# A change to a kernel

A Trainium2 kernel in raw Bass. Each change is traced through the code before it is run; then its result is given, and at the end why.

## The inputs

From the reference program:

~~~python
kernel_name = 'mk_adj_ffn_d1_adj_r2_494dba'
_drawn_inputs = setup_inputs
def setup_inputs(seed: int=0):
    np.random.seed(seed)
    _w = jnp.asarray
    def _rec_inputs():
        import jax
        import jax.numpy as jnp
        _gk = jax.random.key(seed)
        x = -0.0002928 + 1 * jax.random.normal(jax.random.fold_in(_gk, 1), (32, 256, 256), jnp.float32)
        _a = jax.random.bernoulli(jax.random.fold_in(_gk, 2), 0.0625, (32, 256, 256))
        adj = _a.astype(jnp.int32)
        return (x, adj)
    x, adj = _rec_inputs()
    def _L0_gnn_setup():
        import jax, jax.numpy as jnp
        import numpy as np
        NEG_SLOPE = 0.2
        key = jax.random.key(seed)
        k1, k2, k3, k4, k5 = jax.random.split(key, 5)
        B, N, H = (8, 512, 256)
        node_features = jax.random.normal(k1, (B, N, H), dtype=jnp.float32)
        adjacency_matrix = jax.random.randint(k2, (B, N, N), 0, 2, dtype=jnp.int32)
        scale = 1.0 / np.sqrt(2 * H)
        attn_w_src = jax.random.uniform(k3, (H,), jnp.float32, -scale, scale)
        attn_w_dst = jax.random.uniform(k4, (H,), jnp.float32, -scale, scale)
        attn_b = jax.random.uniform(k5, (1,), jnp.float32, -scale, scale)
        return {'node_features': node_features, 'adjacency_matrix': adjacency_matrix, 'attn_w_src': attn_w_src, 'attn_w_dst': attn_w_dst, 'attn_b': attn_b}
    _L0_gnn_all = _L0_gnn_setup()
    _L0_gnn_in = {k: v for k, v in _L0_gnn_all.items() if k in ('attn_w_src', 'attn_w_dst', 'attn_b')}
    del _L0_gnn_all
    def _L0_ffn_setup():
        import jax, jax.numpy as jnp
        import numpy as np
        H = 256
        FF = 4 * H
        E = 8
        K = 2
        B, S = (4, 2048)
        key = jax.random.key(seed)
        ks = jax.random.split(key, 4)
        s = 0.02
        return {'x': jax.random.normal(ks[0], (B, S, H), dtype=jnp.float32), 'Wg': jax.random.normal(ks[1], (H, E), dtype=jnp.float32) * s, 'bg': jnp.zeros((E,), dtype=jnp.float32), 'W1': jax.random.normal(ks[2], (E, H, FF), dtype=jnp.float32) * s, 'b1': jnp.zeros((E, FF), dtype=jnp.float32), 'W2': jax.random.normal(ks[3], (E, FF, H), dtype=jnp.float32) * s, 'b2': jnp.zeros((E, H), dtype=jnp.float32)}
    _L0_ffn_all = _L0_ffn_setup()
    _L0_ffn_in = {k: v for k, v in _L0_ffn_all.items() if k in ('Wg', 'bg', 'W1', 'b1', 'W2', 'b2')}
    del _L0_ffn_all
    return {'x': x, 'adj': adj, 'L0_gnn_attn_w_src': _L0_gnn_in['attn_w_src'], 'L0_gnn_attn_w_dst': _L0_gnn_in['attn_w_dst'], 'L0_gnn_attn_b': _L0_gnn_in['attn_b'], 'L0_ffn_Wg': _L0_ffn_in['Wg'], 'L0_ffn_bg': _L0_ffn_in['bg'], 'L0_ffn_W1': _L0_ffn_in['W1'], 'L0_ffn_b1': _L0_ffn_in['b1'], 'L0_ffn_W2': _L0_ffn_in['W2'], 'L0_ffn_b2': _L0_ffn_in['b2']}
def setup_inputs(seed=0):
    import zlib
    import numpy as np
    out = dict(_drawn_inputs(seed))
    spreads = {'L0_ffn_bg': (0.0, 0.1), 'L0_ffn_b1': (0.0, 0.35), 'L0_ffn_b2': (0.0, 0.1)}
    factors = {}
    for name, (base, spread) in spreads.items():
        noise = np.random.default_rng([zlib.crc32(name.encode()), seed]).standard_normal(out[name].shape)
        drawn = base * np.exp(spread * noise) if base else spread * noise
        out[name] = jnp.asarray(drawn.astype(out[name].dtype))
    for name, factor in factors.items():
        out[name] = (out[name] * factor).astype(out[name].dtype)
    return out
~~~

## The kernel

This version passes the check below. Parts that the changes do not touch are left out, as marked.

~~~python
from contextlib import ExitStack
import concourse.bass as bass
from concourse import mybir
F32 = mybir.dt.float32
F16 = mybir.dt.float16
BF16 = mybir.dt.bfloat16
I32 = mybir.dt.int32
ALU = mybir.AluOpType
ACT = mybir.ActivationFunctionType
AX = mybir.AxisListType
P = 128
GRAPHS = 32
N = 256
H = 256
E = 8
FF = 1024
RB = N // P
KT = H // P
FT = FF // P
# ... lines 20 to 23 left out
TILES = (2 * TOKENS) // TILE + E - 1
REGION = TOKENS + TILE
NULL_BASE = E * REGION
WORDS = H + 4
EPS = 1e-5
# ... lines 29 to 41 stand in the diff
        self.i = unit * m + o
    def back(self, n):
        return At(self.unit, self.m, self.o - n)
    def slot(self, n):
        return self.o % n
    def turn(self, n):
        return (self.unit // n) * self.m + self.o // n
    def within(self, n):
        return not isinstance(self.i, int) or 0 <= self.i < n
    def past(self, n):
        return not isinstance(self.i, int) or self.i >= n
def capped(value, n):
    return min(value, n) if isinstance(value, int) else value
def build_gat_moe(nc, x, adj, w_src, w_dst, attn_b, w_gate, b_gate, w1, b1, w2, b2, out):
# ... lines 56 to 62 left out
    with ctx:
        def sb(name, shape, dt):
            return ctx.enter_context(nc.sbuf_tensor(name, shape, dt))[tuple(slice(0, n) for n in shape)]
        def sem(name):
            return ctx.enter_context(nc.semaphore(name))
        ctx.enter_context(nc.allow_non_contiguous_dma(reason="a few small vectors"))
        ctx.enter_context(nc.allow_low_precision(reason="places are whole numbers below 2^24"))
        W = sb("W", [P, E * 4 * HALF], F16)
        arena_at = [4 * 4 * HALF]
        def arena(words, dt=F32):
            a = arena_at[0]
            arena_at[0] += 2 * words
            assert arena_at[0] <= E * 4 * HALF
            v = W[:, a:a + 2 * words]
            return v if dt == F16 else v.bitcast(dt)
        xb = [arena(RB * H).rearrange("p (r h) -> p r h", r=RB) for _ in range(8)]
        adjb = [arena(RB * N, I32).rearrange("p (r n) -> p r n", r=RB) for _ in range(4)]
        nf = [arena(RB * (H + 2)).rearrange("p (r h) -> p r h", r=RB) for _ in range(4)]
        nfT = [arena(KT * N).rearrange("p (k n) -> p k n", k=KT) for _ in range(2)]
        noedge = [arena(RB * N // 2, BF16).rearrange("p (r n) -> p r n", r=RB) for _ in range(2)]
        diag = [arena(RB * P).rearrange("p (j n) -> p j n", j=RB) for _ in range(2)]
# ... lines 84 to 90 stand in the diff
        row_region = sb("row_region", [P, 2 * COLS * WORDS], F32)
        rowbuf = row_region[:, :].rearrange("p (c w) -> p c w", w=WORDS)
        x2 += [sb(f"x2_{i}", [P, RB, H], F32) for i in range(2)]
# ... lines 94 to 102 left out
        yout = [sb(f"yout{i}", [P, SUB, H], F32) for i in range(2)]
        place_tok = [sb(f"place_tok{i}", [P, SUB], I32) for i in range(2)]
        place_w = [sb(f"place_w{i}", [P, SUB], F32) for i in range(2)]
# ... lines 106 to 111 stand in the diff
        minus_eye = sb("minus_eye", [P, RB, N], F32)
        rank = sb("rank", [P, COLS, E], F32)
        expert_no = sb("expert_no", [P, E + 1], F32)
        tile_no = sb("tile_no", [P, TILES], F32)
# ... lines 116 to 121 left out
        b1_rows = sb("b1_rows", [E * FT, P], F32)
        b1T = sb("b1T", [P, E * FT], F32)
# ... lines 124 to 136 stand in the diff
        rm = sb("rm", [P, RB], F32)
        ebias = [sb(f"ebias{i}", [P, 2, RB], F32) for i in range(2)]
# ... lines 139 to 144 left out
        top1 = sb("top1", [P, COLS], F32)
        top2 = sb("top2", [P, COLS], F32)
        rank1 = sb("rank1", [P, COLS], F32)
# ... lines 148 to 150 left out
        gate_w1 = sb("gate_w1", [P, COLS], F32)
# ... lines 152 to 161 left out
        past = e1_both[:, 0:TILES * (E + 1)].rearrange("p (t e) -> p t e", e=E + 1)
        tile_e = sb("tile_e", [P, TILES], F32)
        tile_rank = sb("tile_rank", [P, TILES], F32)
        tile_b = sb("tile_b", [P, TILES], F32)
# ... lines 166 to 168 left out
        bank = [ctx.enter_context(nc.psum_tensor(f"bank{i}", [P, 512], F32)) for i in range(4)]
        o_ps = ctx.enter_context(nc.psum_tensor("o_ps", [P, RB, 512], F32))
# ... lines 171 to 184 stand in the diff
        h_ps = [b[:, :].rearrange("p (f n) -> p f n", f=2) for b in h_ps]
        y_ps = [o_ps[:, i, :].rearrange("p (s h) -> p s h", s=SUB) for i in range(2)]
# ... lines 187 to 192 left out
        vconst_done = sem("vconst_done")
        trash_zeroed = sem("trash_zeroed")
        b1_turned = sem("b1_turned")
# ... lines 196 to 202 stand in the diff
        ad_ready = sem("ad_ready")
        ad_copied = sem("ad_copied")
        diag_ready = sem("diag_ready")
        mask_ready = sem("mask_ready")
# ... lines 207 to 215 stand in the diff
        xn_ready = sem("xn_ready")
# ... lines 217 to 219 left out
        logits_copied = sem("logits_copied")
# ... lines 221 to 224 left out
        place_steps = sem("place_steps")
# ... lines 226 to 242 left out
        added = sem("added")
# ... lines 244 to 257 stand in the diff
                tick(At(U, k // U, k % U))
# ... lines 259 to 273 left out
        def _(sp):
# ... lines 275 to 281 left out
            def load_adj(g):
                if g.within(GRAPHS):
                    if g.past(4):
                        sp.wait_ge(mask_ready, g.i - 3)
                    settle(sp, "sp")
                    sp.dma_start(adjb[g.slot(4)], adj_rows[bass.ds(g.i, 1)].rearrange("g p r n -> (g p) r n"))\
                        .then_inc(adj_in[g.slot(4)], 16)
            def store_x2(g):
                if g.within(GRAPHS):
                    sp.wait_ge(x2_steps, 3 * (g.i + 1))
                    settle(sp, "sp")
                    sp.dma_start(out_rows[bass.ds(g.i, 1)].rearrange("g p r h -> (g p) r h"), x2[g.slot(4)])\
                        .then_inc(x2_stored[g.slot(4)], 16)
            def load_w(q):
                if q >= 2:
                    sp.wait_ge(w_lo, q - 1)
                src = w1_rows if q % 2 == 0 else w2_rows
                sp.dma_start(stage[q % 2][:, :].rearrange("p (k f) -> p k f", k=KT if q % 2 == 0 else FT),
                             src[q // 2]).then_inc(w_in[q % 2], 16)
# ... lines 301 to 310 left out
            sp.dma_start(b1_rows[:, :], b1.rearrange("e (t p) -> (e t) p", p=P)).then_inc(vectors_in, 16)
# ... lines 312 to 323 stand in the diff
                    sp.wait_ge(vconst_done, 1)
                    sp.dma_start(out[TOKENS:TOKENS + TRASH, :], template[:, 0, 0:H]).then_inc(trash_zeroed, 16)
                if isinstance(k.i, int) and k.i == GRAPHS + 2:
                    sp.wait_ge(const_steps, CONSTS)
# ... lines 328 to 332 left out
            sp.wait_ge(plan_steps, PLAN)
# ... lines 334 to 358 left out
        def _(pool):
            done = [0]
            def const(ins):
                done[0] += 1
                ins.then_inc(const_steps, 1)
                pool.wait_ge(const_steps, done[0])
            const(nc.gpsimd.memset(ident[:, :], 0.0))
# ... lines 366 to 371 stand in the diff
            for i in range(4):
                const(nc.gpsimd.memset(nf[i][:, :, H:H + 1], 1.0))
# ... lines 374 to 391 left out
            pool.wait_ge(vconst_done, 1)
            const(nc.gpsimd.iota(template[:, 0, H:H + 1].bitcast(I32), pattern=[[0, 1]], base=TOKENS,
                                 channel_multiplier=1))
# ... lines 395 to 420 stand in the diff
                    pool.wait_ge(place_steps, PLACE * (g.turn(BATCH) + 1))
                    settle(pool, "pool")
                    for r in range(RB):
                        c = RB * g.slot(8) + r
                        for places in (slot_1, slot_2):
                            nc.gpsimd.indirect_dma_start(rows, bass.IndirectOffsetOnAxis(ap=places[:, c:c + 1], axis=0),
                                                         rowbuf[:, c, :], None).then_inc(scatter_done[g.slot(8)], 16)
            def free(g):
                if g.within(GRAPHS):
# ... lines 430 to 439 stand in the diff
                pool.wait_ge(s, 16 * GRAPHS // 4)
            pool.wait_ge(trash_zeroed, 16)
            def step(t):
# ... lines 443 to 453 left out
                if t.within(TILES):
                    pool.wait_ge(xr_in[t.slot(2)], 16 * (t.turn(2) + 1))
# ... lines 456 to 460 left out
        def _(sc):
            nc_act = nc.scalar.activation
            def exps(g):
# ... lines 464 to 495 stand in the diff
                    if g.past(2):
                        sc.wait_ge(logits_ready, g.i - 1)
                    nc_act(xnT[g.slot(2)], xnT_ps, ACT.Copy).then_inc(xnT_copied, 1)
            def gate(b):
                sc.wait_ge(choose_steps, CHOOSE * (b + 1))
                nc_act(gate_e[:, :], gate_e[:, :], ACT.Exp).then_inc(gate_exp, 1)
            def split_hi(q):
                sc.wait_ge(w_in[q % 2], 16 * (q // 2 + 1))
                if q // 2 >= 4:
                    sc.wait_ge(plan_steps, PLAN)
                    for s in x2_stored:
                        sc.wait_ge(s, 16 * GRAPHS // 4)
# ... lines 508 to 520 stand in the diff
            sc.wait_ge(passed["act"], 1)
            ticks(sc, tick)
            for q in range(4):
                split_hi(q)
            def x_hi(t):
                if t.within(TILES):
                    sc.wait_ge(xT_ready, t.i + 1)
                    if t.past(2):
                        sc.wait_ge(hidden_ready, 4 * (t.i - 1))
                    nc_act(xTh[t.slot(2)][:, :, :], xT_ps, ACT.Copy).then_inc(xT_hi, 1)
            def silu(t):
                if t.within(TILES):
                    e = sc.value_load(tile_expert[0:1, bass.ds(t.i, 1)], min_val=0, max_val=E - 1)
                    for j in range(4):
# ... lines 535 to 538 left out
                        for f in range(2):
                            ins = nc_act(act[j % 2][:, f, :], h_ps[j][:, f, :], ACT.Silu,
                                         bias=b1T[:, bass.ds(e * FT + 2 * j + f, 1)], scale=1.0 / WSCALE)
                        ins.then_inc(silu_ready, 1)
            def weigh(t):
                if t.within(TILES):
# ... lines 545 to 548 left out
                    for s in range(SUB):
                        nc_act(yout[t.slot(2)][:, s, :], ysum[t.slot(2)][:, s, :], ACT.Copy,
                               scale=place_w[t.slot(2)][:, s:s + 1]).then_inc(yout_ready, 1)
            sc.wait_ge(b1_ready, 1)
            sc.wait_ge(plan_steps, PLAN)
            nc_act(gate_e[:, 0:1], ones[:, 0:1], ACT.Silu).then_inc(passed["act"], 1)
# ... lines 555 to 562 left out
            steps(sc, step)
        @block.vector
# ... lines 565 to 577 stand in the diff
            def stats1(g):
                if g.within(GRAPHS):
                    dve.wait_ge(x_in[g.slot(8)], 16 * (g.turn(8) + 1))
                    if g.past(1):
                        dve.wait_ge(stats1_steps, 4 * g.i)
                    for r in range(RB):
# ... lines 584 to 593 stand in the diff
                    if g.past(1):
                        dve.wait_ge(stats2_steps, 4 * g.i)
# ... lines 596 to 634 stand in the diff
                    if g.past(2):
                        dve.wait_ge(scores_ready, g.i - 1)
                    v.tensor_tensor(noedge[g.slot(2)], adjb[g.slot(4)], minus_eye[:, :, :], ALU.is_equal)\
                        .then_inc(mask_ready, 1)
# ... lines 639 to 649 stand in the diff
                n = [0]
                def link(ins):
                    n[0] += 1
                    ins.then_inc(rowmax_steps, 1)
                    dve.wait_ge(rowmax_steps, 5 * g.i + n[0])
                a = ad[g.slot(2)][:, :, 0]
                dve.wait_ge(ad_copied, g.i + 1)
                dve.wait_ge(scores_ready, g.i + 1)
# ... lines 658 to 661 left out
                if g.past(2):
                    dve.wait_ge(exp_ready, 4 * (g.i - 1))
                link(v.tensor_tensor(ebias[g.slot(2)][:, 0, :], a, rm[:, :], ALU.subtract))
                link(v.scalar_tensor_tensor(out=ebias[g.slot(2)][:, 1, :], in0=a, scalar=SLOPE, in1=rm[:, :],
# ... lines 666 to 676 stand in the diff
                    if g.past(1):
                        dve.wait_ge(x2_steps, 3 * g.i)
                    v.reciprocal(rinv[:, :], o_ps[:, :, H]).then_inc(x2_steps, 1)
                    dve.wait_ge(x2_steps, 3 * g.i + 1)
                    if g.past(4):
                        dve.wait_ge(x2_stored[g.slot(4)], 16 * g.turn(4))
                    if g.past(4):
                        dve.wait_ge(xn_ready, 2 * (g.i - 3))
                    for r in range(RB):
                        v.scalar_tensor_tensor(out=x2[g.slot(4)][:, r, :], in0=o_ps[:, r, 0:H], scalar=rinv[:, r:r + 1],
                                               in1=xb[g.slot(8)][:, r, :], op0=ALU.mult, op1=ALU.add)\
                            .then_inc(x2_steps, 1)
            def copy_logits(g):
                if g.within(GRAPHS):
                    dve.wait_ge(logits_ready, g.i + 1)
                    c = RB * g.slot(BATCH)
                    v.tensor_tensor(lg[:, c:c + RB, :], lg_ps, bg_sb[:, :, :], ALU.add).then_inc(logits_copied, 1)
            def over_experts(a):
                return a.unsqueeze(2).to_broadcast((P, COLS, E))
            def choose(b):
                n = [0]
                def link(ins):
                    n[0] += 1
                    ins.then_inc(choose_steps, 1)
                    dve.wait_ge(choose_steps, CHOOSE * b + n[0])
# ... lines 702 to 713 left out
                link(v.tensor_tensor(hit[:, :, :], hit[:, :, :], rank[:, :, :], ALU.mult))
                link(v.tensor_reduce(rank2[:, :], hit[:, :, :], AX.X, ALU.max))
# ... lines 716 to 722 stand in the diff
                def link(ins):
                    n[0] += 1
                    ins.then_inc(place_steps, 1)
                    dve.wait_ge(place_steps, PLACE * b + n[0])
# ... lines 727 to 738 left out
                link(v.reciprocal(gate_w1[:, :], gate_w1[:, :]))
                link(v.tensor_tensor(rowbuf[:, mine, H + 1], gate_e[:, :], gate_w1[:, :], ALU.mult))
# ... lines 741 to 765 stand in the diff
                n[0] += 1
                ins.then_inc(plan_steps, 1)
                dve.wait_ge(plan_steps, n[0])
# ... lines 769 to 787 left out
            link(v.tensor_tensor(past[:, :, :], past[:, :, :], over_tiles(coef[:, :], E + 1), ALU.mult))
            link(v.tensor_reduce(tile_b[:, :], past[:, :, :], AX.X, ALU.add))
# ... lines 790 to 796 stand in the diff
                a = w_at(q // 2, 2 * (q % 2))
                v.scalar_tensor_tensor(out=W[:, a + HALF:a + 2 * HALF], in0=stage[q % 2][:, :], scalar=WSCALE,
                                       in1=W[:, a:a + HALF], op0=ALU.mult, op1=ALU.subtract).then_inc(w_lo, 1)
# ... lines 800 to 852 left out
        def _(pe):
# ... lines 854 to 857 left out
            def turn_nf(g):
                if g.within(GRAPHS):
# ... lines 860 to 862 left out
                    for r in range(RB):
                        for k in range(KT):
                            ins = tp(nfT_ps[:, k, r * P:(r + 1) * P], nf[g.slot(4)][:, r, k * P:(k + 1) * P],
                                     ident[:, :])
                    ins.then_inc(nfT_ready, 1)
            def attend(g):
                if g.within(GRAPHS):
                    pe.wait_ge(probsT_ready, g.i + 1)
                    if g.past(1):
                        pe.wait_ge(x2_steps, 3 * g.i)
                    for r in range(RB):
                        for j in range(RB):
                            ins = mm(o_ps[:, r, 0:H + 1], probsT[g.slot(2)][:, j, r * P:(r + 1) * P],
                                     nf[g.slot(4)][:, j, 0:H + 1], start=(j == 0), stop=(j == RB - 1))
                    ins.then_inc(attn_ready, 1)
            def node_scores(g):
                if g.within(GRAPHS):
# ... lines 880 to 889 stand in the diff
                                     start=(k == 0), stop=(k == KT - 1))
# ... lines 891 to 897 stand in the diff
                    for j in range(RB):
# ... lines 899 to 917 stand in the diff
                    if g.past(1):
                        pe.wait_ge(xnT_copied, g.i)
                    for r in range(RB):
                        for k in range(KT):
                            ins = tp(xnT_ps[:, k, r * P:(r + 1) * P],
                                     rowbuf[:, RB * g.slot(8) + r, k * P:(k + 1) * P], ident[:, :])
                    ins.then_inc(xnT_ready, 1)
# ... lines 925 to 939 stand in the diff
                    mm(pre_ps[:, c + 1:COLS, :], ones_bf[:, :],
                       sel[:, c:c + 1, :].to_broadcast((P, COLS - 1 - c, E)), start=False, stop=(c == COLS - 2))
                for c in range(COLS):
# ... lines 943 to 957 stand in the diff
                if t.within(TILES):
                    pe.wait_ge(xr_in[t.slot(2)], 16 * (t.turn(2) + 1))
                    if t.past(1):
                        pe.wait_ge(xT_lo, t.i)
                    for s in range(SUB):
                        for k in range(KT):
                            ins = tp(xT_ps[:, k, s * P:(s + 1) * P], xr[t.slot(2)][:, s, k * P:(k + 1) * P],
                                     ident[:, :])
                    ins.then_inc(xT_ready, 1)
            def hidden(t):
                if t.within(TILES):
# ... lines 969 to 972 left out
                    for j in range(4):
# ... lines 974 to 976 left out
                        for f in (2 * j, 2 * j + 1):
                            n = 0
                            for k in range(KT):
                                for part, xT in ((0, xTh), (0, xTl), (1, xTh)):
                                    at = (part * HALF + k * FF + f * P)
                                    ins = mm(h_ps[j][:, f % 2, :], W[:, bass.ds(e * (4 * HALF) + at, P)],
# ... lines 983 to 1025 left out
~~~

## The check

Each version is built for the chip and then run in the instruction-level simulator with its race detector on. The run must end, and the outputs must be finite and agree with the reference within bounds. A version can fail by a data race, a semaphore race, a deadlock, NaN or inf, wrong values, a read of memory that it has not written, or a refusal by the build. The simulator fills memory that was never written with NaN and refuses most reads of bytes that still belong to an earlier tile.

## Change 1, to the kernel above

~~~diff
--- before.py
+++ after.py
@@ -29,13 +29,11 @@
 SLOPE = 0.2
 BIG = 1e30
 WSCALE = 256.0
-MAGIC = 1597463007.0
 U = 8
 BATCH = 4
 COLS = BATCH * RB
 HALF = KT * FF
-LN_STEPS = 13
-STAGES = 40
+STAGES = 45
 class At:
     def __init__(self, unit, m, o):
         self.unit, self.m, self.o = unit, m, o
@@ -84,7 +82,6 @@
         e1_both = arena(2 * RB * N)
         e1 = [e1_both[:, i * RB * N:(i + 1) * RB * N].rearrange("p (r n) -> p r n", r=RB) for i in range(2)]
         e2 = [arena(RB * N).rearrange("p (r n) -> p r n", r=RB) for _ in range(2)]
-        e1T = arena(RB * N).rearrange("p (j n) -> p j n", j=RB)
         probsT = [arena(RB * N).rearrange("p (j n) -> p j n", j=RB) for _ in range(2)]
         x2 = [arena(RB * H).rearrange("p (r h) -> p r h", r=RB) for _ in range(2)]
         xnT = [arena(KT * N).rearrange("p (k n) -> p k n", k=KT) for _ in range(2)]
@@ -106,6 +103,8 @@
         place_q = sb("place_q", [P, SUB], F32)
         ident = sb("ident", [P, P], F32)
         ones = sb("ones", [P, P], F32)
+        eps = sb("eps", [P, RB], F32)
+        minus_half = sb("minus_half", [P, RB], F32)
         ones_bf = sb("ones_bf", [P, P], BF16)
         minus_big = sb("minus_big", [P, P], BF16)
         before = sb("before", [P, P], BF16)
@@ -124,13 +123,14 @@
         b2_sb = sb("b2_sb", [P, E, H], F32)
         stat1 = sb("stat1", [P, RB, 6], F32)
         stat2 = sb("stat2", [P, RB, 6], F32)
-        mv = [sb(f"mv{i}", [P, 2 * RB, 2], F32) for i in range(2)]
-        rstd = [sb(f"rstd{i}", [P, 2 * RB], F32) for i in range(2)]
+        mv1 = [sb(f"mv1_{i}", [P, RB, 2], F32) for i in range(2)]
+        mv2 = [sb(f"mv2_{i}", [P, RB, 2], F32) for i in range(2)]
+        var1 = sb("var1", [P, RB], F32)
+        var2 = sb("var2", [P, RB], F32)
+        rstd1 = [sb(f"rstd1_{i}", [P, RB], F32) for i in range(2)]
+        rstd2 = [sb(f"rstd2_{i}", [P, RB], F32) for i in range(2)]
+        shift1 = [sb(f"shift1_{i}", [P, RB], F32) for i in range(2)]
         shift2 = [sb(f"shift2_{i}", [P, RB], F32) for i in range(2)]
-        nv = sb("nv", [P, 2 * RB], F32)
-        nhalf = sb("nhalf", [P, 2 * RB], F32)
-        ny = sb("ny", [P, 2 * RB], F32)
-        nt = sb("nt", [P, 2 * RB], F32)
         ad = [sb(f"ad{i}", [P, RB, 2], F32) for i in range(2)]
         rmax = sb("rmax", [P, RB], F32)
         rz = sb("rz", [P, RB], F32)
@@ -171,14 +171,13 @@
         bank += [None, None] + [ctx.enter_context(nc.psum_tensor(f"bank{i}", [P, 512], F32)) for i in (6, 7)]
         nfT_ps = bank[0][:, :].rearrange("p (k n) -> p k n", k=KT)
         s_ps = bank[1][:, :].rearrange("p (r n) -> p r n", r=RB)
-        e1T_ps = bank[2][:, :].rearrange("p (j n) -> p j n", j=RB)
-        e2T_ps = bank[3][:, :].rearrange("p (j n) -> p j n", j=RB)
+        probsT_ps = bank[2][:, :].rearrange("p (j n) -> p j n", j=RB)
         xnT_ps = bank[6][:, :].rearrange("p (k n) -> p k n", k=KT)
         small = bank[7]
         ad_ps = small[:, 0:RB * 2].rearrange("p (r a) -> p r a", r=RB)
-        lg_ps = small[:, 16:16 + RB * E].rearrange("p (r e) -> p r e", r=RB)
-        pre_ps = small[:, 64:64 + COLS * E].rearrange("p (c e) -> p c e", c=COLS)
-        tot_ps = small[:, 128:128 + E]
+        lg_ps = bank[3][:, 0:RB * E].rearrange("p (r e) -> p r e", r=RB)
+        pre_ps = bank[3][:, 64:64 + COLS * E].rearrange("p (c e) -> p c e", c=COLS)
+        tot_ps = bank[3][:, 128:128 + E]
         b1T_ps = small[:, 256:256 + E * FT]
         xT_ps = bank[0][:, :].rearrange("p (k n) -> p k n", k=KT)
         h_ps = [bank[1], bank[2], bank[3], bank[6]]
@@ -196,7 +195,10 @@
         b1_ready = sem("b1_ready")
         stats1_steps = sem("stats1_steps")
         stats2_steps = sem("stats2_steps")
-        root_steps = sem("root_steps")
+        root1_steps = sem("root1_steps")
+        root2_steps = sem("root2_steps")
+        shift1_ready = sem("shift1_ready")
+        shift2_ready = sem("shift2_ready")
         nf_ready = sem("nf_ready")
         nfT_ready = sem("nfT_ready")
         nfT_copied = sem("nfT_copied")
@@ -207,9 +209,8 @@
         scores_ready = sem("scores_ready")
         rowmax_steps = sem("rowmax_steps")
         exp_ready = sem("exp_ready")
-        e1T_ready = sem("e1T_ready")
-        e2T_ready = sem("e2T_ready")
-        e1T_copied = sem("e1T_copied")
+        probs_ready = sem("probs_ready")
+        probs_turned = sem("probs_turned")
         probsT_ready = sem("probsT_ready")
         attn_ready = sem("attn_ready")
         x2_steps = sem("x2_steps")
@@ -244,14 +245,14 @@
         passed = {k: sem(f"passed_{k}") for k in ("pe", "act", "dve", "pool", "sp")}
         def settle(eng, who):
             eng.sem_inc(passed[who], 1)
-        CONSTS = 21
-        CHOOSE = 14
-        PLACE = 13
-        PLAN = 19
+        CONSTS = 23
+        CHOOSE = 13
+        PLACE = 12
+        PLAN = 18
         def ticks(eng, tick):
-            for k in range(U):
-                tick(At(U, 0, k))
-            with eng.Fori(1, GRAPHS // U) as m:
+            for k in range(2 * U):
+                tick(At(U, k // U, k % U))
+            with eng.Fori(2, GRAPHS // U) as m:
                 for k in range(U):
                     tick(At(U, m, k))
             for k in range(GRAPHS, STAGES):
@@ -312,12 +313,11 @@
             sp.dma_start(b2_sb[:, :, :].rearrange("p e h -> p (e h)"),
                          b2.rearrange("(a e) h -> a (e h)", a=1).to_broadcast((P, E * H))).then_inc(vectors_in, 16)
             def tick(k):
-                store_x2(k.back(8))
+                store_x2(k.back(9))
+                if not (isinstance(k.i, int) and k.i == 1):
+                    load_adj(k.back(1))
                 if not (isinstance(k.i, int) and k.i == 0):
                     load_x(k)
-                g = k.back(3)
-                if not (isinstance(g.i, int) and g.i == 0):
-                    load_adj(g)
                 if isinstance(k.i, int) and k.i == U - 1:
                     load_w(0)
                     load_w(1)
@@ -366,6 +366,8 @@
             const(nc.gpsimd.affine_select(out=ident[:, :], in_=ident[:, :], compare_op=ALU.not_equal, fill=1.0,
                                           base=0, pattern=[[-1, P]], channel_multiplier=1))
             const(nc.gpsimd.memset(ones[:, :], 1.0))
+            const(nc.gpsimd.memset(eps[:, :], EPS))
+            const(nc.gpsimd.memset(minus_half[:, :], -0.5))
             const(nc.gpsimd.memset(minus_eye[:, :, :], 0.0))
             const(nc.gpsimd.affine_select(out=minus_eye[:, :, :], in_=minus_eye[:, :, :], compare_op=ALU.not_equal,
                                           fill=-1.0, base=0, pattern=[[P, RB], [-1, N]], channel_multiplier=1))
@@ -395,26 +397,34 @@
             const(nc.gpsimd.iota(template[:, 1, H:H + 1].bitcast(I32), pattern=[[0, 1]], base=TOKENS,
                                  channel_multiplier=1))
             assert done[0] == CONSTS, done
-            def normalise(g):
-                if g.within(GRAPHS):
-                    pool.wait_ge(root_steps, LN_STEPS * (g.i + 1))
-                    if g.past(4):
-                        pool.wait_ge(attn_ready, g.i - 3)
+            def root1(g):
+                if g.within(GRAPHS):
+                    pool.wait_ge(stats1_steps, 4 * (g.i + 1))
+                    if g.past(1):
+                        pool.wait_ge(root1_steps, 2 * g.i)
                     settle(pool, "pool")
-                    p = g.slot(2)
-                    for r in range(RB):
-                        nc.gpsimd.tensor_scalar(nf[g.slot(4)][:, r, 0:H], xb[g.slot(8)][:, r, :],
-                                                mv[p][:, r, 0:1], rstd[p][:, r:r + 1],
-                                                ALU.subtract, ALU.mult).then_inc(nf_ready, 1)
-            def spread(g):
-                if g.within(GRAPHS):
-                    pool.wait_ge(ad_copied, g.i + 1)
-                    if g.past(2):
-                        pool.wait_ge(scores_ready, g.i - 1)
+                    nc.gpsimd.tensor_tensor(var1[:, :], mv1[g.slot(2)][:, :, 1], eps[:, :], ALU.add)\
+                        .then_inc(root1_steps, 1)
+                    pool.wait_ge(root1_steps, 2 * g.i + 1)
+                    if g.past(2):
+                        pool.wait_ge(nf_ready, 2 * (g.i - 1))
                     settle(pool, "pool")
-                    for j in range(RB):
-                        nc.gpsimd.tensor_scalar(diag[g.slot(2)][:, j, :], ident[:, :], ad[g.slot(2)][:, j, 1:2], None,
-                                                ALU.mult).then_inc(diag_ready, 1)
+                    nc.gpsimd.tensor_tensor(rstd1[g.slot(2)][:, :], var1[:, :], minus_half[:, :], ALU.pow)\
+                        .then_inc(root1_steps, 1)
+            def root2(g):
+                if g.within(GRAPHS):
+                    pool.wait_ge(stats2_steps, 4 * (g.i + 1))
+                    if g.past(1):
+                        pool.wait_ge(root2_steps, 2 * g.i)
+                    settle(pool, "pool")
+                    nc.gpsimd.tensor_tensor(var2[:, :], mv2[g.slot(2)][:, :, 1], eps[:, :], ALU.add)\
+                        .then_inc(root2_steps, 1)
+                    pool.wait_ge(root2_steps, 2 * g.i + 1)
+                    if g.past(2):
+                        pool.wait_ge(xn_ready, 2 * (g.i - 1))
+                    settle(pool, "pool")
+                    nc.gpsimd.tensor_tensor(rstd2[g.slot(2)][:, :], var2[:, :], minus_half[:, :], ALU.pow)\
+                        .then_inc(root2_steps, 1)
             def scatter(g):
                 if g.within(GRAPHS):
                     pool.wait_ge(xn_ready, 2 * (g.i + 1))
@@ -430,10 +440,10 @@
                     pool.wait_ge(scatter_done[g.slot(8)], 64 * (g.turn(8) + 1))
                     pool.sem_inc(rows_free, 1)
             def tick(k):
-                normalise(k)
-                spread(k.back(1))
-                scatter(k.back(8))
-                free(k.back(8))
+                scatter(k.back(13))
+                root1(k)
+                root2(k.back(5))
+                free(k.back(13))
             pool.sem_inc(rows_free, 8)
             ticks(pool, tick)
             for i, s in enumerate(x2_stored):
@@ -464,32 +474,41 @@
                 if g.within(GRAPHS):
                     sc.wait_ge(rowmax_steps, 5 * (g.i + 1))
                     if g.past(2):
-                        sc.wait_ge(e2T_ready, g.i - 1)
+                        sc.wait_ge(probs_turned, g.i - 1)
                     for r in range(RB):
                         nc_act(e1[g.slot(2)][:, r, :], s_ps[:, r, :], ACT.Exp,
                                bias=ebias[g.slot(2)][:, 0, r:r + 1]).then_inc(exp_ready, 1)
                         nc_act(e2[g.slot(2)][:, r, :], s_ps[:, r, :], ACT.Exp,
                                bias=ebias[g.slot(2)][:, 1, r:r + 1], scale=SLOPE).then_inc(exp_ready, 1)
+            def normalise(g):
+                if g.within(GRAPHS):
+                    sc.wait_ge(shift1_ready, g.i + 1)
+                    if g.past(4):
+                        sc.wait_ge(attn_ready, g.i - 3)
+                    p = g.slot(2)
+                    for r in range(RB):
+                        nc_act(nf[g.slot(4)][:, r, 0:H], xb[g.slot(8)][:, r, :], ACT.Identity,
+                               bias=shift1[p][:, r:r + 1], scale=rstd1[p][:, r:r + 1]).then_inc(nf_ready, 1)
             def copy_nfT(g):
                 if g.within(GRAPHS):
                     sc.wait_ge(nfT_ready, g.i + 1)
                     if g.past(2):
                         sc.wait_ge(ad_ready, g.i - 1)
                     nc_act(nfT[g.slot(2)], nfT_ps, ACT.Copy).then_inc(nfT_copied, 1)
-            def copy_e1T(g):
-                if g.within(GRAPHS):
-                    sc.wait_ge(e1T_ready, g.i + 1)
-                    if g.past(1):
-                        sc.wait_ge(probsT_ready, g.i)
-                    nc_act(e1T, e1T_ps, ACT.Copy).then_inc(e1T_copied, 1)
+            def copy_probsT(g):
+                if g.within(GRAPHS):
+                    sc.wait_ge(probs_turned, g.i + 1)
+                    if g.past(2):
+                        sc.wait_ge(attn_ready, g.i - 1)
+                    nc_act(probsT[g.slot(2)], probsT_ps, ACT.Copy).then_inc(probsT_ready, 1)
             def normalise2(g):
                 if g.within(GRAPHS):
-                    sc.wait_ge(root_steps, LN_STEPS * (g.i + 4))
+                    sc.wait_ge(shift2_ready, g.i + 1)
                     sc.wait_ge(rows_free, g.i + 1)
-                    p = (g.o + 3) % 2
+                    p = g.slot(2)
                     for r in range(RB):
                         nc_act(rowbuf[:, RB * g.slot(8) + r, 0:H], x2[g.slot(4)][:, r, :], ACT.Identity,
-                               bias=shift2[p][:, r:r + 1], scale=rstd[p][:, RB + r:RB + r + 1]).then_inc(xn_ready, 1)
+                               bias=shift2[p][:, r:r + 1], scale=rstd2[p][:, r:r + 1]).then_inc(xn_ready, 1)
             def copy_xnT(g):
                 if g.within(GRAPHS):
                     sc.wait_ge(xnT_ready, g.i + 1)
@@ -508,13 +527,14 @@
                 a = w_at(q // 2, 2 * (q % 2))
                 nc_act(W[:, a:a + HALF], stage[q % 2][:, :], ACT.Copy, scale=WSCALE).then_inc(w_hi, 1)
             def tick(k):
-                normalise2(k.back(4))
+                normalise2(k.back(6))
+                normalise(k.back(1))
+                exps(k.back(3))
+                copy_probsT(k.back(4))
                 copy_nfT(k.back(1))
-                exps(k.back(2))
-                copy_xnT(k.back(4))
-                copy_e1T(k.back(2))
-                b = k.back(8)
-                if k.o % BATCH == 0 and b.within(GRAPHS):
+                copy_xnT(k.back(6))
+                b = k.back(11)
+                if k.o % BATCH == 3 and b.within(GRAPHS):
                     gate(b.turn(BATCH))
             sc.wait_ge(const_steps, 3)
             nc_act(gate_e[:, 0:1], ones[:, 0:1], ACT.Exp).then_inc(passed["act"], 1)
@@ -565,13 +585,11 @@
         def _(dve):
             v = nc.vector
             v.memset(template[:, :, :], 0.0).then_inc(vconst_done, 1)
-            for i in range(2):
-                v.memset(mv[i][:, :, :], 1.0).then_inc(vconst_done, 1)
             v.memset(ad_bias[:, :, :], 0.0).then_inc(vconst_done, 1)
-            dve.wait_ge(vconst_done, 4)
+            dve.wait_ge(vconst_done, 2)
             dve.wait_ge(vectors_in, 16 * 8)
             v.tensor_copy(ad_bias[:, :, 0], attn_b_sb[:, 0:1].to_broadcast((P, RB))).then_inc(vconst_done, 1)
-            dve.wait_ge(vconst_done, 5)
+            dve.wait_ge(vconst_done, 3)
             dve.wait_ge(const_steps, CONSTS)
             dve.wait_ge(b1_turned, 1)
             v.tensor_copy(b1T[:, :], b1T_ps).then_inc(b1_ready, 1)
@@ -584,10 +602,10 @@
                         v.bn_stats(stat1[:, r, :], xb[g.slot(8)][:, r, :]).then_inc(stats1_steps, 1)
                     dve.wait_ge(stats1_steps, 4 * g.i + 2)
                     if g.past(2):
-                        dve.wait_ge(nf_ready, 2 * (g.i - 1))
+                        dve.wait_ge(shift1_ready, g.i - 1)
                     settle(dve, "dve")
                     for r in range(RB):
-                        v.bn_aggr(mv[g.slot(2)][:, r, :], stat1[:, r, :]).then_inc(stats1_steps, 1)
+                        v.bn_aggr(mv1[g.slot(2)][:, r, :], stat1[:, r, :]).then_inc(stats1_steps, 1)
             def stats2(g):
                 if g.within(GRAPHS):
                     dve.wait_ge(x2_steps, 3 * (g.i + 1))
@@ -596,39 +614,27 @@
                     for r in range(RB):
                         v.bn_stats(stat2[:, r, :], x2[g.slot(4)][:, r, :]).then_inc(stats2_steps, 1)
                     dve.wait_ge(stats2_steps, 4 * g.i + 2)
+                    if g.past(2):
+                        dve.wait_ge(shift2_ready, g.i - 1)
                     settle(dve, "dve")
                     for r in range(RB):
-                        v.bn_aggr(mv[(g.o + 3) % 2][:, RB + r, :], stat2[:, r, :]).then_inc(stats2_steps, 1)
-            def roots(k):
-                if not k.within(GRAPHS + 3):
-                    return
-                n = [0]
-                def link(ins):
-                    n[0] += 1
-                    ins.then_inc(root_steps, 1)
-                    dve.wait_ge(root_steps, LN_STEPS * k.i + n[0])
-                p = k.slot(2)
-                dve.wait_ge(stats1_steps, 4 * capped(k.i + 1, GRAPHS))
-                if k.past(3):
-                    dve.wait_ge(stats2_steps, 4 * (k.i - 2))
-                link(v.tensor_scalar(nv[:, :], mv[p][:, :, 1], EPS, None, ALU.add))
-                link(v.tensor_scalar(nhalf[:, :], nv[:, :], -0.5, None, ALU.mult))
-                link(v.tensor_scalar(ny[:, :].bitcast(I32), nv[:, :].bitcast(I32), -0.5, MAGIC, ALU.mult, ALU.add))
-                for i in range(3):
-                    link(v.tensor_tensor(nt[:, :], ny[:, :], ny[:, :], ALU.mult))
-                    link(v.tensor_tensor(nt[:, :], nt[:, :], nhalf[:, :], ALU.mult))
-                    if i < 2:
-                        link(v.scalar_tensor_tensor(out=ny[:, :], in0=nt[:, :], scalar=1.5, in1=ny[:, :],
-                                                    op0=ALU.add, op1=ALU.mult))
-                if k.past(2):
-                    dve.wait_ge(nf_ready, 2 * capped(k.i - 1, GRAPHS))
-                if k.past(5):
-                    dve.wait_ge(xn_ready, 2 * (k.i - 4))
-                link(v.scalar_tensor_tensor(out=rstd[p][:, :], in0=nt[:, :], scalar=1.5, in1=ny[:, :],
-                                            op0=ALU.add, op1=ALU.mult))
-                link(v.scalar_tensor_tensor(out=shift2[p][:, :], in0=mv[p][:, RB:2 * RB, 0], scalar=-1.0,
-                                            in1=rstd[p][:, RB:2 * RB], op0=ALU.mult, op1=ALU.mult))
-                assert n[0] == LN_STEPS, n
+                        v.bn_aggr(mv2[g.slot(2)][:, r, :], stat2[:, r, :]).then_inc(stats2_steps, 1)
+            def shifts1(g):
+                if g.within(GRAPHS):
+                    dve.wait_ge(root1_steps, 2 * (g.i + 1))
+                    if g.past(2):
+                        dve.wait_ge(nf_ready, 2 * (g.i - 1))
+                    p = g.slot(2)
+                    v.scalar_tensor_tensor(out=shift1[p][:, :], in0=mv1[p][:, :, 0], scalar=-1.0, in1=rstd1[p][:, :],
+                                           op0=ALU.mult, op1=ALU.mult).then_inc(shift1_ready, 1)
+            def shifts2(g):
+                if g.within(GRAPHS):
+                    dve.wait_ge(root2_steps, 2 * (g.i + 1))
+                    if g.past(2):
+                        dve.wait_ge(xn_ready, 2 * (g.i - 1))
+                    p = g.slot(2)
+                    v.scalar_tensor_tensor(out=shift2[p][:, :], in0=mv2[p][:, :, 0], scalar=-1.0, in1=rstd2[p][:, :],
+                                           op0=ALU.mult, op1=ALU.mult).then_inc(shift2_ready, 1)
             def mask(g):
                 if g.within(GRAPHS):
                     dve.wait_ge(adj_in[g.slot(4)], 16 * (g.turn(4) + 1))
@@ -639,11 +645,15 @@
             def copy_ad(g):
                 if g.within(GRAPHS):
                     dve.wait_ge(ad_ready, g.i + 1)
-                    if g.past(2):
-                        dve.wait_ge(rowmax_steps, 5 * (g.i - 1))
-                    if g.past(2):
-                        dve.wait_ge(diag_ready, 2 * (g.i - 1))
                     v.tensor_tensor(ad[g.slot(2)][:, :, :], ad_ps, ad_bias[:, :, :], ALU.add).then_inc(ad_copied, 1)
+            def spread(g):
+                if g.within(GRAPHS):
+                    dve.wait_ge(ad_copied, g.i + 1)
+                    if g.past(2):
+                        dve.wait_ge(scores_ready, g.i - 1)
+                    v.tensor_tensor(diag[g.slot(2)], ident[:, :].unsqueeze(1).to_broadcast((P, RB, P)),
+                                    ad[g.slot(2)][:, :, 1:2].to_broadcast((P, RB, P)), ALU.mult)\
+                        .then_inc(diag_ready, 1)
             def row_max(g):
                 if not g.within(GRAPHS):
                     return
@@ -666,11 +676,9 @@
                                             op0=ALU.mult, op1=ALU.subtract))
             def join(g):
                 if g.within(GRAPHS):
-                    dve.wait_ge(e2T_ready, g.i + 1)
-                    dve.wait_ge(e1T_copied, g.i + 1)
-                    if g.past(2):
-                        dve.wait_ge(attn_ready, g.i - 1)
-                    v.tensor_tensor(probsT[g.slot(2)], e2T_ps, e1T, ALU.max).then_inc(probsT_ready, 1)
+                    dve.wait_ge(exp_ready, 4 * (g.i + 1))
+                    p = g.slot(2)
+                    v.tensor_tensor(e1[p], e1[p], e2[p], ALU.max).then_inc(probs_ready, 1)
             def residual(g):
                 if g.within(GRAPHS):
                     dve.wait_ge(attn_ready, g.i + 1)
@@ -716,7 +724,6 @@
                 link(v.tensor_tensor(second[:, :, :], rank[:, :, :], over_experts(rank2[:, :]), ALU.is_equal))
                 link(v.tensor_tensor(sel[:, :, :], first[:, :, :], second[:, :, :], ALU.add))
                 link(v.tensor_tensor(gate_e[:, :], top2[:, :], top1[:, :], ALU.subtract))
-                link(v.tensor_scalar(gate_w1[:, :], rank1[:, :], 1.0, None, ALU.mult))
                 assert n[0] == CHOOSE, n
             def place(b, half):
                 n = [0]
@@ -741,25 +748,25 @@
                 link(v.tensor_tensor(rowbuf[:, mine, H + 2], gate_w1[:, :], rowbuf[:, mine, H + 1], ALU.subtract))
                 link(v.tensor_scalar(rowbuf[:, mine, H].bitcast(I32), rowbuf[:, mine, H].bitcast(I32),
                                      2 * BATCH * N, None, ALU.add))
-                link(v.tensor_copy(top1[:, :], top2[:, :]))
                 assert n[0] == PLACE, n
             def tick(k):
-                b = k.back(9)
-                if k.o % BATCH == 1 and b.within(GRAPHS):
-                    half = (b.o // BATCH) % 2
-                    place(b.turn(BATCH), half)
-                row_max(k.back(2))
+                shifts2(k.back(6))
+                shifts1(k.back(1))
+                row_max(k.back(3))
+                copy_ad(k.back(2))
+                spread(k.back(2))
+                b = k.back(12)
+                if k.o % BATCH == 0 and b.within(GRAPHS):
+                    place(b.turn(BATCH), (b.o // BATCH) % 2)
+                copy_logits(k.back(7))
+                residual(k.back(5))
+                stats2(k.back(5))
                 stats1(k)
-                copy_logits(k.back(5))
-                copy_ad(k.back(1))
-                residual(k.back(3))
-                stats2(k.back(3))
-                roots(k)
-                mask(k)
-                b = k.back(8)
-                if k.o % BATCH == 0 and b.within(GRAPHS):
+                mask(k.back(1))
+                join(k.back(3))
+                b = k.back(10)
+                if k.o % BATCH == 2 and b.within(GRAPHS):
                     choose(b.turn(BATCH))
-                join(k.back(2))
             ticks(dve, tick)
             n = [0]
             def link(ins):
@@ -790,7 +797,6 @@
             link(v.scalar_tensor_tensor(out=tile_b[:, :], in0=tile_no[:, :], scalar=float(TILE), in1=tile_b[:, :],
                                         op0=ALU.mult, op1=ALU.add))
             link(v.tensor_scalar(tile_base[:, :], tile_b[:, :], float(NULL_BASE), None, ALU.min))
-            link(v.tensor_copy(tile_b[:, 0:1], tile_no[:, 0:1]))
             assert n[0] == PLAN, n
             def split_lo(q):
                 dve.wait_ge(w_hi, q + 1)
@@ -880,10 +886,6 @@
                     pe.wait_ge(nfT_copied, g.i + 1)
                     if g.past(1):
                         pe.wait_ge(ad_copied, g.i)
-                    if g.past(4):
-                        pe.wait_ge(logits_copied, g.i - 3)
-                    if g.o % BATCH == 0 and g.past(8):
-                        pe.wait_ge(place_steps, PLACE * capped(g.back(8).turn(BATCH) + 1, GRAPHS // BATCH))
                     for r in range(RB):
                         for k in range(KT):
                             ins = mm(ad_ps[:, r, :], nfT[g.slot(2)][:, k, r * P:(r + 1) * P], w_sd[:, k, :],
@@ -891,7 +893,7 @@
                     ins.then_inc(ad_ready, 1)
             def edge_scores(g):
                 if g.within(GRAPHS):
-                    pe.wait_ge(diag_ready, 2 * (g.i + 1))
+                    pe.wait_ge(diag_ready, g.i + 1)
                     pe.wait_ge(mask_ready, g.i + 1)
                     if g.past(1):
                         pe.wait_ge(exp_ready, 4 * g.i)
@@ -899,19 +901,16 @@
                         mm(s_ps[:, :, j * P:(j + 1) * P], ones[:, :],
                            diag[g.slot(2)][:, j, :].unsqueeze(1).to_broadcast((P, RB, P)), start=(j == 0), stop=False)
                     mm(s_ps, minus_big[:, :], noedge[g.slot(2)], start=False, stop=True).then_inc(scores_ready, 1)
-            def turn_exps(g):
-                if g.within(GRAPHS):
-                    pe.wait_ge(exp_ready, 4 * (g.i + 1))
-                    if g.past(1):
-                        pe.wait_ge(e1T_copied, g.i)
+            def turn_probs(g):
+                if g.within(GRAPHS):
+                    pe.wait_ge(probs_ready, g.i + 1)
                     if g.past(1):
                         pe.wait_ge(probsT_ready, g.i)
-                    for src, dst, ready in ((e1, e1T_ps, e1T_ready), (e2, e2T_ps, e2T_ready)):
-                        for r in range(RB):
-                            for j in range(RB):
-                                ins = tp(dst[:, j, r * P:(r + 1) * P], src[g.slot(2)][:, r, j * P:(j + 1) * P],
-                                         ident[:, :])
-                        ins.then_inc(ready, 1)
+                    for r in range(RB):
+                        for j in range(RB):
+                            ins = tp(probsT_ps[:, j, r * P:(r + 1) * P], e1[g.slot(2)][:, r, j * P:(j + 1) * P],
+                                     ident[:, :])
+                    ins.then_inc(probs_turned, 1)
             def turn_xn(g):
                 if g.within(GRAPHS):
                     pe.wait_ge(xn_ready, 2 * (g.i + 1))
@@ -925,15 +924,17 @@
             def gate_logits(g):
                 if g.within(GRAPHS):
                     pe.wait_ge(xnT_copied, g.i + 1)
-                    pe.wait_ge(ad_copied, capped(g.i + 4, GRAPHS))
                     if g.past(1):
                         pe.wait_ge(logits_copied, g.i)
+                    if g.o % BATCH == 1 and g.past(4):
+                        pe.wait_ge(place_steps, PLACE * g.turn(BATCH))
                     for r in range(RB):
                         for k in range(KT):
                             ins = mm(lg_ps[:, r, :], xnT[g.slot(2)][:, k, r * P:(r + 1) * P], wg_sb[:, k, :],
                                      start=(k == 0), stop=(k == KT - 1))
                     ins.then_inc(logits_ready, 1)
             def count(b):
+                pe.wait_ge(logits_copied, capped(BATCH * b + BATCH + 1, GRAPHS))
                 pe.wait_ge(choose_steps, CHOOSE * b + 12)
                 mm(pre_ps, before[:, :], sel[:, :, :], start=True, stop=False)
                 for c in range(COLS - 1):
@@ -943,15 +944,15 @@
                     ins = mm(tot_ps, ones_bf[:, :], sel[:, c, :], start=(c == 0), stop=(c == COLS - 1))
                 ins.then_inc(prefix_ready, 1)
             def tick(k):
+                attend(k.back(5))
+                node_scores(k.back(2))
+                gate_logits(k.back(7))
+                turn_probs(k.back(4))
                 turn_nf(k.back(1))
-                attend(k.back(3))
-                node_scores(k.back(1))
-                turn_xn(k.back(4))
-                turn_exps(k.back(2))
-                edge_scores(k.back(1))
-                gate_logits(k.back(4))
-                b = k.back(8)
-                if k.o % BATCH == 0 and b.within(GRAPHS):
+                turn_xn(k.back(6))
+                edge_scores(k.back(2))
+                b = k.back(11)
+                if k.o % BATCH == 3 and b.within(GRAPHS):
                     count(b.turn(BATCH))
             ticks(pe, tick)
             def turn_x(t):
~~~

### Trace

1. Hunks, in order.
- Constants: `MAGIC` and `LN_STEPS` go; `STAGES` 40 to 45.
- Buffers: `e1T` leaves the arena. `eps`, `minus_half`, `mv1/mv2`, `var1/var2`, `rstd1/rstd2` and `shift1` are added; the Newton scratch goes.
- PSUM: one `probsT_ps` in bank 2; `lg_ps`, `pre_ps`, `tot_ps` move to bank 3; `ad_ps` and `b1T_ps` stay in bank 7.
- Semaphores: `root1_steps`, `root2_steps`, `shift1_ready`, `shift2_ready`, `probs_ready`, `probs_turned` replace four.
- Counts: CONSTS 23, CHOOSE 13, PLACE 12, PLAN 18; 16 ticks unrolled, loop from m=2.
- SP: store at lag 9, adjacency at lag 1.
- Pool: two memsets; `root1`, `root2` with `pow`; scatter and free at lag 13.
- ACT: takes `normalise` and `copy_probsT`; new lags.
- DVE: `shifts1`, `shifts2`, `spread`, in-place `join`; filler links go.
- PE: new waits, `turn_probs`, new lags.

2. Counts. Pool gains two `const` calls: 21+2=23. ACT's `const_steps` wait of 3 still covers ident memset, select, ones, since the additions follow `ones`. DVE's vconst increments are template, `ad_bias`, copy, matching waits 2 and 3. One link goes from each of choose, place, plan. In choose the tail is `sel`=12, `gate_e`=13, so count's `CHOOSE * b + 12` still names `sel`. The removed writes to `gate_w1`, `top1` and `tile_b` were fillers at the end; the reads in the left-out part of place cannot be checked, but scaling `rank1` into `gate_w1` is no gate weight.

3. Does the loop start with a negative graph? m=2 starts at k=16; the largest lag, 13, gives graph 3. `normalise` gets 15 and `residual` 11, so a symbolic `past` of True agrees in these. Place at k=16 has o=-12, turn 2*2-3=1, half (-3)%2=1. At k=20, turn 2, half 0. The last scatter is graph 31 at k=44, the last of 45 stages; the last place is batch 7 at k=40.

4. First layer-norm chain, graph 0: `bn_aggr` brings `stats1_steps` to 4; Pool adds `eps` into `var1` (root1_steps 1), waits 1, and pow gives 2. `shifts1` waits 2; ACT waits `shift1_ready` 1. For graph 2, `bn_aggr` into mv1[0] waits `shift1_ready` 1, which is after both readers of mv1[0]. Pow into rstd1[0] waits `nf_ready` 2, graph 0 normalised; shift1[0] waits the same. For graph 31 the waits are 30 for shift1 and 60 for nf. `var1` is protected by `root1_steps` 2*g. Values: x*rstd - mean*rstd equals the former expression.

5. Second chain: same shape with `xn_ready`. Pool's operands are all SBUF, fp32 and [P, RB], so the PSUM prohibition is not touched. Whether a Pool tensor_tensor takes `pow`, the Trainium skill does not say; no printed line contradicts it. Variance plus 1e-5 is positive, so pow yields no NaN. The old memset of `mv` served slots read before stats2; `root2` reads only after `stats2_steps` 4*(g+1), so its removal exposes nothing.

6. Bank 3 question: can PE write logits while DVE reads `pre_ps`? The Trainium skill's PSUM page makes same-bank access by two engines a collision. Batch 0: gate_logits(4) runs at tick 11, then count(0), which waits `logits_copied` 5, so graph 4 has been read out. gate_logits(5), tick 12, has o%4==1 and waits place_steps 12; DVE's place(0) at tick 12 precedes its `copy_logits(5)`. Middle, k=24: g=17, turn 4, wait 48, place(3) at tick 24. Last: g=29 waits 84, place(6) at tick 36; count(7) caps at 32. All closed, with no circle, since place needs count at tick 11 and gate at ACT tick 11.

7. The start flags in bank 3: `start=True` for logits clears bits, but `pre_ps` and `tot_ps` groups finish within count, with no logits matmul between. The later logits flag leaves data alone.

8. Bank 7: DVE's `b1T_ps` read precedes DVE's stats and the wait chain to node_scores(0). Later graphs wait `ad_copied`. The dropped logits/place waits guarded only tiles that moved away.

9. Exponentials. exps(g) writes e1, e2 after `probs_turned` g-1, so graph g-2 was joined and turned. `join` waits 4*(g+1), PE waits `probs_ready`; `probsT_ps` reuse waits `probsT_ready` g; `probsT` slot reuse waits `attn_ready` g-1, attend(g-2). For graph 2 these are 1, 2 and 1. The transpose of a maximum equals the maximum of transposes. The later `past` alias on e1 comes after residual(31), which waits for attention 31 and hence turn_probs(31).

10. `copy_ad` lost both guards. Does copy_ad(2) overwrite ad[0] under a reader? Tick 4 issues row_max(1) first; it waits scores_ready 2, hence diag_ready 2, so spread(0) finished; its links wait up to rowmax_steps 10, so row_max(0) finished. The general case is the same. `diag_ready` now rises by one, and edge_scores waits g+1; `diag` reuse waits scores_ready g-1.

11. Deadlock, one tick k. DVE opens with shifts needing Pool tick k-1; row_max needs PE's edge of tick k-1. PE attend(k-5) needs ACT tick k-1, and node_scores(k-2) needs ACT's copy_nfT of k-1. DVE copy_ad then proceeds. ACT normalise(k-1) needs shifts1 of tick k and attend(k-5); exps needs row_max; copy_probsT(k-4) needs PE turn_probs, whose join was tick k-1. PE turn_nf needs ACT normalise, earlier on ACT. PE turn_xn needs normalise2, first on ACT. PE edge_scores needs spread, and exps(k-3), earlier than anything ACT waits on it for. DVE join needs exps. No cycle.

12. Rows. normalise2(g), tick g+6, needs rows_free g+1, so g-7 frees; free(g-8) is Pool tick g+5. That scatter waits place at DVE tick at most g+4. Place(b) rewriting batch b-2's columns follows xn of 4b+3, which needed 4b-4 frees. Closed.

13. SP: adjacency 0 is skipped at k=1 as it was skipped before for g=0. load_adj(4) at tick 5 waits mask_ready 1, mask(0) at tick 1. store_x2(g) at tick g+9 serves residual(g+4), also tick g+9, and SP's earlier waits are on prior ticks. nf[g] reuse waits attn_ready g-3. load_x's wait is left out and unchanged.

14. choose(b) at tick 4b+10 follows copy_logits(4b+3) on DVE; copy_logits(4b+4), tick 4b+11, follows choose. Only a left-out read of `lg` in place could suffer, and none is printed.

15. No fault found. The riskiest new access is logits written to bank 3 beside place's reads, closed by `pe.wait_ge(place_steps, PLACE * g.turn(BATCH))` and count's `logits_copied` wait. Remaining doubt rests on Pool's pow and left-out lines. The forecast is a pass.

Verdict before the run: it passes the check (chance of passing: 83 in 100).

### Result

The version passed the check.

## Why change 1 passed

A near version deadlocked:

~~~text
DeadlockException: Deadlock detected!
simulate(): machine quiescent with 22 timeline(s) still parked — deadlock:
  Core 0: DVE waits for PE, PE waits for DVE.
  The program has branches, so an instruction said to be still to come may never run.
  Core 0: DVE is stuck at I-4236 (TensorTensor, kernel.py:701): logits_ready (Sem154) is 5 and must be >= 6. PE I-6774 (Matmult, kernel.py:933) would add 1, but comes 3 instructions after I-6771, where PE is stuck; 18 more instructions would add to it.
[cut]
~~~

From that version to this one:

~~~diff
--- before.py
+++ after.py
@@ -756,8 +756,8 @@
                 copy_ad(k.back(2))
                 spread(k.back(2))
-                copy_logits(k.back(7))
                 b = k.back(12)
                 if k.o % BATCH == 0 and b.within(GRAPHS):
                     place(b.turn(BATCH), (b.o // BATCH) % 2)
+                copy_logits(k.back(7))
                 residual(k.back(5))
                 stats2(k.back(5))
~~~

The easiest place to break is bank 3, where the change puts `lg_ps` beside `pre_ps` and `tot_ps`. PE may not write the next batch's logits there while DVE's `place` may still read the counts. The skill page on PSUM makes two engines in one bank and quadrant at once a collision. The guard is `pe.wait_ge(place_steps, PLACE * g.turn(BATCH))`, reached when `g.o % BATCH == 1`.

That guard makes DVE order matter. At tick 12, `gate_logits(5)` needs `place_steps` 12, and `copy_logits(5)` needs `logits_ready` 6. DVE must therefore issue `place(0)` before `copy_logits(5)`, and this version does. Of `logits_copied`, `count(0)` asks only for 5, which graph 4's copy gives at tick 11, so `place(0)` can run.

The near version had `copy_logits(k.back(7))` above `place`. DVE then parked on `logits_ready` 5, needing 6, as the message says. PE's I-6774, three instructions after the stuck I-6771, is the fourth of graph 5's four matmuls. I-6771 is likely the first, held by the `place_steps` wait, though the message does not print that wait. `place(0)` stood behind the parked copy, which closes the circle. DVE runs its queue in order, so `place(0)` could not pass the parked copy.

The trace in hindsight. The forecast was right. Step 6 decided it: it took tick 12, a middle trip (g=17, wait 48, `place(3)` at tick 24) and the last (g=29, wait 84, `place(6)` at tick 36), and noted that `place(0)` precedes `copy_logits(5)` on DVE. All of these recount. Step 11's tick-by-tick deadlock check leaves out this pair and relies on step 6 for it.

The result settles, for the build and simulator, the doubt of step 5 about `pow` in a Pool tensor_tensor. It also bears out step 2's guess that the removed links were fillers, which rested on left-out lines of `place`, and steps 13 and 14, which touched the unseen `load_x` wait and unseen reads of `lg`. Behaviour on a chip is not run.

To carry over. When results of two pipelines are moved into one PSUM bank and a wait is added to keep them apart, check on the reading engine that the step that satisfies the wait is issued before any step that needs what the waiting engine produces next, at the first, a middle and the last batch.
